# A change to a kernel

A Trainium2 kernel in raw Bass. Each change is traced through the code before it is run; then its result is given, and at the end why.

## The reference

~~~python
import numpy as np
import jax
import jax.numpy as jnp
def _softmax(x, axis=-1):
    return jax.nn.softmax(x, axis=axis)
def _gelu(x):
    return jax.nn.gelu(x, approximate=True)
def _silu(x):
    return jax.nn.silu(x)
def _sigmoid(x):
    return jax.nn.sigmoid(x)
def _layernorm(x, axis=-1, eps=1e-5):
    m = jnp.mean(x, axis=axis, keepdims=True)
    v = jnp.var(x, axis=axis, keepdims=True)
    return (x - m) / jnp.sqrt(v + eps)
def _scatter_add(tgt, idx, src, axis=0):
    return tgt.at[idx].add(src)
def _segment_sum(src, seg, n):
    return jax.ops.segment_sum(src, seg, n)
kernel_name = 'mk_conv_seq_d1_conv_nhwc768_1cf10e'
def setup_inputs(seed: int = 0):
    np.random.seed(seed)
    _w = jnp.asarray
    def _rec_inputs():
        import jax
        import jax.numpy as jnp
        _gk = jax.random.key(seed)
        x = -4.65e-05 + 0.9999 * jax.random.normal(jax.random.fold_in(_gk, 1), (1, 256, 256, 768), jnp.float32)
        return x
    x = _rec_inputs()
    def _L0_conv_setup():
        import jax, jax.numpy as jnp
        import numpy as np
        SPARSITY_THRESHOLD = 0.01
        HARD_THRESH_FRAC = 1.0
        def softshrink(x, lam):
            return jnp.where(x > lam, x - lam, jnp.where(x < -lam, x + lam, jnp.zeros_like(x)))
        def compl_mul_add_act(a, b, c):
            tmp = jnp.einsum('bxykis,kiot->stbxyko', a, b)
            real = tmp[0, 0] - tmp[1, 1]
            imag = tmp[1, 0] + tmp[0, 1]
            return jnp.stack([real, imag], axis=-1) + c
        key = jax.random.key(seed)
        k = jax.random.split(key, 5)
        B, H, W, C = (1, 256, 256, 768)
        nb, bs, factor = (8, 96, 1)
        scale = 0.02
        return {'x': jax.random.normal(k[0], (B, H, W, C), dtype=jnp.float32), 'w1': scale * jax.random.normal(k[1], (nb, bs, bs * factor, 2), dtype=jnp.float32), 'b1': scale * jax.random.normal(k[2], (nb, bs * factor, 2), dtype=jnp.float32), 'w2': scale * jax.random.normal(k[3], (nb, bs * factor, bs, 2), dtype=jnp.float32), 'b2': scale * jax.random.normal(k[4], (nb, bs, 2), dtype=jnp.float32)}
    _L0_conv_all = _L0_conv_setup()
    _L0_conv_in = {k: v for k, v in _L0_conv_all.items() if k in ('w1', 'b1', 'w2', 'b2', )}
    del _L0_conv_all
    return {
        "x": x,
        "L0_conv_w1": _L0_conv_in["w1"],
        "L0_conv_b1": _L0_conv_in["b1"],
        "L0_conv_w2": _L0_conv_in["w2"],
        "L0_conv_b2": _L0_conv_in["b2"],
    }
def reference(x, L0_conv_w1, L0_conv_b1, L0_conv_w2, L0_conv_b2):
    import jax
    import jax.numpy as jnp
    def _L0_conv_ref(x, w1, b1, w2, b2):
        import jax, jax.numpy as jnp
        import numpy as np
        SPARSITY_THRESHOLD = 0.01
        HARD_THRESH_FRAC = 1.0
        def softshrink(x, lam):
            return jnp.where(x > lam, x - lam, jnp.where(x < -lam, x + lam, jnp.zeros_like(x)))
        def compl_mul_add_act(a, b, c):
            tmp = jnp.einsum('bxykis,kiot->stbxyko', a, b)
            real = tmp[0, 0] - tmp[1, 1]
            imag = tmp[1, 0] + tmp[0, 1]
            return jnp.stack([real, imag], axis=-1) + c
        bias = x
        dtype = x.dtype
        B, H, W, C = x.shape
        nb, bs = (w1.shape[0], w1.shape[1])
        total_modes = H // 2 + 1
        kept_modes = int(total_modes * HARD_THRESH_FRAC)
        lo = total_modes - kept_modes
        hi = min(total_modes + kept_modes, H)
        xf = jnp.fft.rfft2(x.astype(jnp.float32), axes=(1, 2), norm='ortho')
        xf = xf.reshape(B, H, W // 2 + 1, nb, bs)
        xs = jnp.stack([xf.real, xf.imag], axis=-1)
        sub = xs[:, lo:hi, :kept_modes]
        o1 = jax.nn.relu(compl_mul_add_act(sub, w1, b1))
        o2 = jnp.zeros_like(xs).at[:, lo:hi, :kept_modes].set(compl_mul_add_act(o1, w2, b2))
        o2 = softshrink(o2, SPARSITY_THRESHOLD)
        xc = (o2[..., 0] + 1j * o2[..., 1]).reshape(B, H, W // 2 + 1, C)
        out = jnp.fft.irfft2(xc, s=(H, W), axes=(1, 2), norm='ortho').astype(dtype)
        return out + bias
    def _gn(v, G=32, eps=1e-5):
        B_, H_, W_, C_ = v.shape
        g = v.reshape(B_, H_, W_, G, C_ // G)
        m = jnp.mean(g, axis=(1, 2, 4), keepdims=True)
        s = jnp.var(g, axis=(1, 2, 4), keepdims=True)
        return ((g - m) / jnp.sqrt(s + eps)).reshape(v.shape)
    def _ln_c(v, eps=1e-6):
        m = jnp.mean(v, axis=-1, keepdims=True)
        s = jnp.var(v, axis=-1, keepdims=True)
        return (v - m) / jnp.sqrt(s + eps)
    def _ln_t(v, eps=1e-5):
        m = jnp.mean(v, axis=-1, keepdims=True)
        s = jnp.var(v, axis=-1, keepdims=True)
        return (v - m) / jnp.sqrt(s + eps)
    def _to_tokens(v):
        B_, H_, W_, C_ = v.shape
        return v.reshape(B_, H_ * W_, C_)
    def _from_tokens(t, like):
        return t.reshape(like.shape)
    x = _L0_conv_ref(x, L0_conv_w1, L0_conv_b1, L0_conv_w2, L0_conv_b2)
    return x
_drawn_inputs = setup_inputs
def setup_inputs(seed=0):
    import zlib
    import numpy as np
    out = dict(_drawn_inputs(seed))
    spreads = {}
    factors = {'L0_conv_b1': 8.0}
    for name, (base, spread) in spreads.items():
        noise = np.random.default_rng([zlib.crc32(name.encode()), seed]).standard_normal(out[name].shape)
        drawn = base * np.exp(spread * noise) if base else spread * noise
        out[name] = jnp.asarray(drawn.astype(out[name].dtype))
    for name, factor in factors.items():
        out[name] = (out[name] * factor).astype(out[name].dtype)
    return out
~~~

## The kernel

This version passes the check below. Parts that the changes do not touch are left out, as marked.

~~~python
from contextlib import ExitStack
import numpy as np
import concourse.bass as bass
from concourse import mybir
ALU = mybir.AluOpType
ACT = mybir.ActivationFunctionType
F32 = mybir.dt.float32
F32R = mybir.dt.float32r
LAMBDA = float(np.float32(0.01))
SIDE = 256
HALF = SIDE // 2
CHANNELS = 768
BLOCK = 96
NBLOCKS = CHANNELS // BLOCK
GROUPS = 4
GC = CHANNELS // GROUPS
PAIR = 2 * GC
KX = HALF + 1
UNITS = GROUPS * KX
STEPS = 2 * UNITS
QUAD = HALF // 2
WUNITS = GROUPS * QUAD
PITCH = HALF * PAIR + 1024
LEAD = 2
LAG = 6
DMA = 16
LOOP_FROM, LOOPS = 12, 27
SP_FROM, SP_LOOPS = 14, 26
class Index:
    def __init__(self, first, reg=None, stride=0):
        self.first, self.reg, self.stride, self.slot = first, reg, stride, first % 2
    def count(self, times=1, plus=0):
        value = times * self.first + plus
        return value if self.reg is None else self.reg * (times * self.stride) + value
    def uses(self, plus, dmas):
        value = dmas * DMA * (self.first // 2 + plus)
        return value if self.reg is None else self.reg * (dmas * DMA * self.stride // 2) + value
    def __add__(self, n):
        return Index(self.first + n, self.reg, self.stride)
    def __sub__(self, n):
        return self + -n
def group_of(unit):
    return unit // KX
def forward_at(g, u, b, reg):
    pos = 2 * u + b + 4 * LEAD
    if g < GROUPS - 1 and pos // 4 < QUAD + LEAD:
        return Index(QUAD * (g + 1) + pos // 4, reg, 2), pos % 4
    return None, 0
def inverse_at(g, u, b, reg):
    pos = 2 * (u - LAG) + b
    if g >= 1 and pos >= 0:
        return Index(QUAD * (g - 1) + pos // 4, reg, 2), pos % 4
    pos += 2 * KX
    if g >= 2 and pos < 4 * QUAD:
        return Index(QUAD * (g - 2) + pos // 4, reg, 2), pos % 4
    return None, 0
def walk(engine, unit, loop_from=LOOP_FROM, loops=LOOPS):
    for g in range(GROUPS):
        last = KX if g < GROUPS - 1 else (4 * QUAD) // 2 + LAG
        for u in range(loop_from):
            unit(g, u, None)
        with engine.Fori(0, loops) as r:
            for u in range(loop_from, loop_from + 4):
                unit(g, u, r)
        for u in range(loop_from + 4 * loops, last):
            unit(g, u, None)
def walk_w(engine, unit, first, start, end, last):
    for k in range(first, start):
        unit(Index(k))
    with engine.Fori(0, (end - start) // 2) as r:
        for k in range(start, start + 2):
            unit(Index(k, r, 2))
    for k in range(end, last):
        unit(Index(k))
def spectral_conv(nc, x, w1, b1, w2, b2, fwd_w, inv_w, fwd_h, inv_h, out):
    s1 = nc.dram_tensor("s1_scratch", (GROUPS, 2, HALF, PITCH), F32, kind="Internal").ap()
    s2 = nc.dram_tensor("s2_scratch", (GROUPS, 2, HALF, PITCH), F32, kind="Internal").ap()
    with ExitStack() as ctx:
        def sb(name, shape, dt=F32):
            return ctx.enter_context(nc.sbuf_tensor(name, shape, dt))
        def ps(name):
            return ctx.enter_context(nc.psum_tensor(name, [128, 512], F32))
        def sem(name):
            return ctx.enter_context(nc.semaphore(name))
# ... lines 85 to 87 left out
        wmov = sb("wmov", [128, 2, 2, 2, PAIR])
        wout = sb("wout", [128, 2, 2, 2, PAIR])
        vmov = sb("vmov", [128, 2, 2, 2, PAIR])
        xr = sb("xr", [128, 2, 2, 2, 2, GC])
        vev = sb("vev", [128, 2, PAIR])
        vw = sb("vw", [128, 2, 2, PAIR])
        vp = sb("vp", [128, 2, 2, 2, GC])
        yt = sb("yt", [128, 2, 2, 2, 2, GC])
# ... lines 96 to 102 left out
        above = sb("above", [128, 2, 2, 2 * BLOCK])
        shrunk = sb("shrunk", [128, 2, 2, 2 * BLOCK])
        shr_hi = sb("shr_hi", [128, 2, 2, 2, 2 * BLOCK], F32R)
        shr_lo = sb("shr_lo", [128, 2, 2, 2, 2 * BLOCK], F32R)
        sout = sb("sout", [128, 2, 2, 2, GC])
        fw = sb("fw", [128, 2, 128])
        iw = sb("iw", [128, 2, 2, 128])
# ... lines 110 to 114 left out
        h_bank = [ps("h_bank0"), ps("h_bank1")]
        l1_bank, l2_bank = ps("l1_bank"), ps("l2_bank")
        ih_bank = [ps("ih_even"), ps("ih_odd")]
        fwd_bank, inv_bank = ps("fwd_bank"), ps("inv_bank")
        wconst_in, hconst_in, mlp_in = sem("wconst_in"), sem("hconst_in"), sem("mlp_in")
        prepared = sem("prepared")
        x_in = [sem("x_in0"), sem("x_in1")]
# ... lines 122 to 125 left out
        fwd_out = sem("fwd_out")
# ... lines 127 to 133 left out
        above_done, shrunk_done = sem("above_done"), sem("shrunk_done")
        shr_hi_done, shr_lo_done = sem("shr_hi_done"), sem("shr_lo_done")
        ih_mm, ih_out = sem("ih_mm"), sem("ih_out")
        s2_put = [sem("s2_put0"), sem("s2_put1")]
        s2_edge = [sem("s2_edge0"), sem("s2_edge1")]
        v_in = [sem("v_in0"), sem("v_in1")]
# ... lines 140 to 142 left out
        vev_done = sem("vev_done")
        vw_done = sem("vw_done")
        vp_done = sem("vp_done")
        yt_rows = sem("yt_rows")
        yt_done = sem("yt_done")
        y_put = [sem("y_put0"), sem("y_put1")]
# ... lines 149 to 151 left out
        def tile_of(scratch, g, t, q):
            return scratch[g, t, q, 0:HALF * PAIR].rearrange("(h c) -> h c", h=HALF)
        def slots_of(scratch, g, t, row):
            return scratch[g, t].rearrange("(o k) c -> k o c", o=2)[:, :, bass.ts(row, PAIR)]
        def local(k):
            return k.count(1, -QUAD * (k.first // QUAD))
        def mirrored(k):
            if k.first % QUAD == 0:
                return HALF // 2
            value = HALF - k.first % QUAD
            return value if k.reg is None else k.reg * -k.stride + value
        def image(a, k, pair, hh):
            g = k.first // QUAD
            row = a[0, HALF * hh:HALF * (hh + 1)][mirrored(k) if pair else local(k)]
            return row.rearrange("(v w) c -> w v c", v=2)[:, :, g * GC:(g + 1) * GC]
        block = ctx.enter_context(nc.Block())
        @block.sync
        def _(sp):
            def load_rows(tile, k, landed):
                for pair in range(2):
                    for hh in range(2):
                        sp.dma_start(tile[:, k.slot, pair, hh], image(x, k, pair, hh)).then_inc(landed[k.slot], DMA)
            def store_s1(k):
                sp.wait_ge(fwd_out, k.count(4, 4))
# ... lines 176 to 188 left out
            def fwd_unit(k):
                if k.first + 3 < WUNITS:
                    for pair in range(2):
                        sp.wait_ge(hfold_done[pair], k.count(1, 2))
                    load_rows(xt, k + 3, x_in)
                if 1 <= k.first < WUNITS + 1:
                    store_s1(k - 1)
            def load_sin(u):
                g = group_of(u.first)
                v = u.first - KX * g
                if v == 0:
                    for s in range(2):
                        sp.wait_ge(s1_put[s], 4 * DMA * QUAD // 2 * (g + 1))
                    sp.wait_ge(s1_edge, 2 * DMA * (g + 1))
                for t in range(2):
                    sp.dma_start(sin[:, u.slot, t], tile_of(s1, g, t, 0 if v < 2 else u.count(1, -1 - KX * g))) \
                        .then_inc(sin_in[u.slot], DMA)
            def store_s2(u):
# ... lines 207 to 217 left out
                sp.dma_start(im_at[65:128], sout[65:128, u.slot, 1].rearrange("p e c -> p (e c)")) \
                    .then_inc(s2_put[u.slot], DMA)
                sp.dma_start(re_at[64:65, 0:GC], sout[64:65, u.slot, 0, 0]).then_inc(s2_edge[u.slot], DMA)
                sp.dma_start(im_at[64:65, GC:], sout[64:65, u.slot, 1, 1]).then_inc(s2_edge[u.slot], DMA)
            def load_vmov(j):
                g = j.first // QUAD
                if j.first % QUAD == 0:
                    for s in range(2):
                        sp.wait_ge(s2_put[s], 2 * DMA * ((KX * (g + 1) + 1 - s) // 2))
                        sp.wait_ge(s2_edge[s], 2 * DMA * (g + 1))
                if j.first >= 2:
                    sp.wait_ge(inv_mm, j.count(4, -4))
                for t in range(2):
                    part = slice(64 * t, 64 * t + 64)
                    sp.dma_start(vmov[part, j.slot, 0], slots_of(s2, g, t, local(j))).then_inc(v_in[j.slot], DMA)
                    if j.first % QUAD:
                        sp.dma_start(vmov[part, j.slot, 1], slots_of(s2, g, 1 - t, local(j) + QUAD)) \
                            .then_inc(v_in[j.slot], DMA)
                    else:
                        sp.dma_start(vmov[part, j.slot, 1, :, 0:GC], slots_of(s2, g, t, QUAD)[:, :, 0:GC]) \
                            .then_inc(v_in[j.slot], DMA)
                        sp.dma_start(vmov[part, j.slot, 1, :, GC:], slots_of(s2, g, 1 - t, QUAD)[:, :, GC:]) \
                            .then_inc(v_edge, DMA)
            def store_y(j):
                sp.wait_ge(yt_done, j.count(1, 1))
                for pair in range(2):
                    for hh in range(2):
                        sp.dma_start(image(out, j, pair, hh), yt[:, j.slot, pair, hh]).then_inc(y_put[j.slot], DMA)
            def inv_unit(j):
                if (j.first + 1) % QUAD and j.first < WUNITS:
                    load_vmov(j + 1)
                if 1 <= j.first < WUNITS + 1:
                    if j.first >= 3:
                        sp.wait_ge(yt_done, j.count(1, -2))
                    load_rows(xr, j - 1, xr_in)
                if j.first >= 3:
                    store_y(j - 3)
            def unit(g, u, reg):
                at = Index(KX * g + u, reg, 4)
                if at.first + 2 < UNITS:
                    sp.wait_ge(sin_lo_done, at.count(2, 2))
                    load_sin(at + 2)
                if 4 <= at.first < UNITS + 4:
                    store_s2(at - 4)
                for b in range(2):
                    k, tile = forward_at(g, u, b, reg)
                    if k and tile == 0:
                        fwd_unit(k)
                    j, tile = inverse_at(g, u, b, reg)
                    if j and tile == 0:
                        inv_unit(j)
                if u == LAG - 1 and g >= 1:
                    load_vmov(Index(QUAD * (g - 1)))
# ... lines 271 to 281 left out
            sp.dma_start(raw_i[:, 0:512], inv_h).then_inc(hconst_in, DMA)
            sp.dma_start(iw[:, :, :, :], inv_w).then_inc(wconst_in, DMA)
            for pair in range(2):
                sp.wait_ge(hfold_done[pair], 1)
            load_rows(xt, Index(2), x_in)
            walk_w(sp, fwd_unit, 0, 2, QUAD - 4, QUAD + LEAD)
            sp.wait_ge(prepared, PREPARED)
            load_sin(Index(0))
            load_sin(Index(1))
            walk(sp, unit, SP_FROM, SP_LOOPS)
            first = WUNITS - QUAD
            load_vmov(Index(first))
            walk_w(sp, inv_unit, first, first + 4, WUNITS - 2, WUNITS + 3)
            for s in range(2):
                sp.wait_ge(y_put[s], 4 * DMA * WUNITS // 2)
        @block.tensor
        def _(pe):
            def forward_h(u, b):
                n = 2 * u.first + b
                if b == 0:
                    pe.wait_ge(sin_lo_done, u.count(2, 2))
                if n >= 2:
                    pe.wait_ge(spec_lo_done, u.count(2, b - 1))
# ... lines 305 to 347 left out
            def inverse_h(u, b):
                v, e = (u - 2, 0) if b else (u - 3, 1)
                if e == 0:
                    pe.wait_ge(shr_lo_done, v.count(2, 2))
                if v.first >= 1:
                    pe.wait_ge(ih_out, v.count(2, e - 1))
                for p, (part, data) in enumerate(((0, shr_hi), (1, shr_hi), (0, shr_lo))):
                    mm = nc.tensor.matmul(ih_bank[e][:, 0:PAIR], ih[:, part, e], data[:, v.slot, e],
                                          start=p == 0, stop=p == 2)
                mm.then_inc(ih_mm, 1)
            def fwd_tile(k, tile):
                if tile == 0:
                    pe.wait_ge(wfold_done, k.count(2, 2))
                if 4 * k.first + tile >= 1:
                    pe.wait_ge(fwd_out, k.count(4, tile))
                nc.tensor.matmul(fwd_bank[:, 0:PAIR], fw[:, tile // 2], wmov[:, k.slot, tile // 2, tile % 2],
                                 start=True, stop=True).then_inc(fwd_mm, 1)
            def inv_tile(j, tile):
                form, o = tile // 2, tile % 2
                if tile == 0:
                    pe.wait_ge(v_in[j.slot], j.uses(1, 4))
                if o:
                    pe.wait_ge(vev_done, j.count(2, form + 1))
                elif 2 * j.first + form >= 1:
                    pe.wait_ge(vw_done, j.count(2, form))
                if form and j.first % QUAD == 0:
                    if o == 0:
                        pe.wait_ge(v_edge, 2 * DMA * (j.first // QUAD + 1))
                    nc.tensor.matmul(inv_bank[:, 0:GC], iw[:, 0, o], vmov[:, j.slot, 1, o, 0:GC],
                                     start=True, stop=True)
                    nc.tensor.matmul(inv_bank[:, GC:PAIR], iw[:, 1, o], vmov[:, j.slot, 1, o, GC:],
                                     start=True, stop=True).then_inc(inv_mm, 1)
                else:
                    nc.tensor.matmul(inv_bank[:, 0:PAIR], iw[:, form, o], vmov[:, j.slot, form, o],
                                     start=True, stop=True).then_inc(inv_mm, 1)
            def unit(g, u, reg):
                at = Index(KX * g + u, reg, 4)
                for b in range(2):
                    n = 2 * at.first + b
                    if n < STEPS:
                        forward_h(at, b)
                    if 1 <= n < STEPS + 1:
                        layer1(at, b)
                    if 5 <= n < STEPS + 5:
                        inverse_h(at, b)
                    k, tile = forward_at(g, u, b, reg)
                    if k and k.first < WUNITS:
                        fwd_tile(k, tile)
                    j, tile = inverse_at(g, u, b, reg)
                    if j:
                        inv_tile(j, tile)
                    if 2 <= n < STEPS + 2:
                        layer2(at, b)
            def fwd_alone(k):
                for tile in range(4):
                    fwd_tile(k, tile)
            def inv_alone(j):
                for tile in range(4):
                    inv_tile(j, tile)
            pe.wait_ge(wconst_in, 2 * DMA)
            walk_w(pe, fwd_alone, 0, 2, QUAD, QUAD + LEAD)
            pe.wait_ge(prepared, PREPARED)
            walk(pe, unit)
            first = WUNITS - QUAD
            walk_w(pe, inv_alone, first, first + 2, WUNITS, WUNITS)
        @block.scalar
        def _(act):
            def fwd_out_tile(k, tile):
                act.wait_ge(fwd_mm, k.count(4, tile + 1))
                if tile == 0 and k.first >= 2:
                    act.wait_ge(s1_put[k.slot], k.uses(0, 4))
                    if k.first % QUAD == 2:
                        act.wait_ge(s1_edge, 2 * DMA * (k.first // QUAD + 1))
                nc.scalar.activation(wout[:, k.slot, tile // 2, tile % 2], fwd_bank[:, 0:PAIR],
                                     ACT.Copy).then_inc(fwd_out, 1)
            def inv_even(j, form):
                act.wait_ge(inv_mm, j.count(4, 2 * form + 1))
                if j.first >= 1:
                    act.wait_ge(vw_done, j.count(2, form - 1))
                nc.scalar.activation(vev[:, form], inv_bank[:, 0:PAIR], ACT.Copy).then_inc(vev_done, 1)
            def split_sin(u, t):
                if t == 0:
                    act.wait_ge(sin_in[u.slot], u.uses(1, 2))
                    if u.first >= 2:
                        act.wait_ge(h_mm, u.count(2, -2))
                nc.scalar.activation(sin_hi[:, u.slot, t], sin[:, u.slot, t], ACT.Copy).then_inc(sin_hi_done, 1)
            def step(u, b):
                n = 2 * u.first + b
                if 3 <= n < STEPS + 3:
                    act.wait_ge(l2_mm, u.count(2, b - 2))
                    if n >= 5:
                        act.wait_ge(shrunk_done, u.count(2, b - 4))
                    nc.scalar.activation(above[:, (n - 3) % 2].rearrange("p e c -> p (e c)"),
                                         l2_bank[:, 0:PAIR], ACT.Relu, bias=minus2l[:, 0:1]).then_inc(above_done, 1)
                if n < STEPS:
                    act.wait_ge(h_mm, u.count(2, b + 1))
                    if n >= 2:
                        act.wait_ge(l1_mm, u.count(2, b - 1))
                    nc.scalar.activation(spec_hi[0:BLOCK, n % 2].rearrange("p t y -> p (t y)"),
                                         h_bank[b][0:BLOCK, :], ACT.Copy).then_inc(spec_hi_done, 1)
                if 6 <= n < STEPS + 6:
                    v = u - 3
                    act.wait_ge(ih_mm, v.count(2, b + 1))
                    if b == 0 and v.first >= 2:
                        act.wait_ge(s2_put[v.slot], v.uses(0, 2))
                        g = group_of(v.first)
                        if 2 <= v.first - KX * g < 4:
                            act.wait_ge(s2_edge[v.slot], 2 * DMA * (g + 1))
                    nc.scalar.activation(sout[:, v.slot, :, b].rearrange("p t (k c) -> p k t c", k=2),
                                         ih_bank[b][:, 0:PAIR].rearrange("p (k t c) -> p k t c", k=2, t=2),
                                         ACT.Copy).then_inc(ih_out, 1)
                if 3 <= n < STEPS + 3:
                    act.wait_ge(shrunk_done, u.count(2, b - 2))
                    v, blk = (u - 1, 0) if b else (u - 2, 1)
                    if blk == 0 and v.first >= 2:
                        act.wait_ge(ih_mm, v.count(2, -2))
                    nc.scalar.activation(shr_hi[:, v.slot, :, blk], shrunk[:, (n - 3) % 2],
                                         ACT.Copy).then_inc(shr_hi_done, 1)
                if 1 <= n < STEPS + 1:
                    act.wait_ge(l1_mm, u.count(2, b))
                    if n >= 3:
                        act.wait_ge(l2_mm, u.count(2, b - 2))
                    nc.scalar.activation(hid_hi[0:BLOCK, (n - 1) % 2].rearrange("p t y -> p (t y)"),
                                         l1_bank[0:BLOCK, :], ACT.Relu).then_inc(hid_hi_done, 1)
                if u.first + 1 < UNITS:
                    split_sin(u + 1, b)
            def unit(g, u, reg):
                for b in range(2):
                    step(Index(KX * g + u, reg, 4), b)
                    k, tile = forward_at(g, u, b, reg)
                    if k and k.first < WUNITS:
                        fwd_out_tile(k, tile)
                    j, tile = inverse_at(g, u, b, reg)
                    if j and tile % 2 == 0:
                        inv_even(j, tile // 2)
            def fwd_alone(k):
                for tile in range(4):
                    fwd_out_tile(k, tile)
            def inv_alone(j):
                for form in range(2):
                    inv_even(j, form)
            walk_w(act, fwd_alone, 0, 4, QUAD, QUAD + LEAD)
            act.wait_ge(prepared, PREPARED)
            for t in range(2):
                split_sin(Index(0), t)
            walk(act, unit)
            first = WUNITS - QUAD
            walk_w(act, inv_alone, first, first + 2, WUNITS, WUNITS)
        def fold_h(eng, vec, k, pair):
            eng.wait_ge(x_in[k.slot], k.uses(1, 4))
            if k.first >= 1:
                eng.wait_ge(pfold_done, k.count(1, 0))
            vec.tensor_tensor(hf[:, pair, 0], xt[:, k.slot, pair, 0], xt[:, k.slot, pair, 1], ALU.add)
            vec.tensor_tensor(hf[:, pair, 1], xt[:, k.slot, pair, 0], xt[:, k.slot, pair, 1],
                              ALU.subtract).then_inc(hfold_done[pair], 1)
        def fold_p(eng, vec, k):
            for pair in range(2):
# ... lines 505 to 517 left out
        def _(dve):
            steps = [0]
            def prep(instruction):
                steps[0] += 1
                instruction.then_inc(prepared, 1)
                dve.wait_ge(prepared, steps[0])
# ... lines 524 to 548 left out
            def fold_w(k, o):
                if o == 0:
                    dve.wait_ge(pfold_done, k.count(1, 1))
                    if k.first >= 2:
                        dve.wait_ge(fwd_mm, k.count(4, -4))
                halves = [pf[:, :, v].rearrange("p f e c -> p f (e c)") for v in range(2)]
                nc.vector.tensor_tensor(wmov[:, k.slot, o], halves[0], halves[1],
                                        ALU.subtract if o else ALU.add).then_inc(wfold_done, 1)
            def fwd_step(k, tile):
                if tile % 2 and k.first + 1 < WUNITS:
                    fold_w(k + 1, tile // 2)
            def split_sin(u, t):
                dve.wait_ge(sin_hi_done, u.count(2, t + 1))
                nc.vector.tensor_tensor(sin_lo[:, u.slot, t], sin[:, u.slot, t], sin_hi[:, u.slot, t].bitcast(F32),
                                        ALU.subtract).then_inc(sin_lo_done, 1)
            def step(u, b):
                n = 2 * u.first + b
                if 3 <= n < STEPS + 3:
                    s = (n - 3) % 2
                    dve.wait_ge(above_done, u.count(2, b - 2))
                    if n >= 5:
                        dve.wait_ge(shr_lo_done, u.count(2, b - 4))
                    nc.vector.scalar_tensor_tensor(shrunk[:, s].rearrange("p e c -> p (e c)"), l2_bank[:, 0:PAIR],
                                                   0.0, above[:, s].rearrange("p e c -> p (e c)"),
                                                   ALU.min, ALU.add).then_inc(shrunk_done, 1)
                if n < STEPS:
                    dve.wait_ge(spec_hi_done, u.count(2, b + 1))
                    nc.vector.tensor_tensor(spec_lo[:, n % 2].rearrange("p t y -> p (t y)"), h_bank[b][0:BLOCK, :],
                                            spec_hi[0:BLOCK, n % 2].rearrange("p t y -> p (t y)").bitcast(F32),
                                            ALU.subtract).then_inc(spec_lo_done, 1)
                if 3 <= n < STEPS + 3:
                    dve.wait_ge(shr_hi_done, u.count(2, b - 2))
                    v, blk = (u - 1, 0) if b else (u - 2, 1)
                    nc.vector.tensor_tensor(shr_lo[:, v.slot, :, blk], shrunk[:, (n - 3) % 2],
                                            shr_hi[:, v.slot, :, blk].bitcast(F32),
                                            ALU.subtract).then_inc(shr_lo_done, 1)
                if u.first + 1 < UNITS:
                    split_sin(u + 1, b)
                if 1 <= n < STEPS + 1:
                    s = (n - 1) % 2
                    dve.wait_ge(hid_hi_done, u.count(2, b))
                    nc.vector.scalar_tensor_tensor(hid_lo[:, s].rearrange("p t y -> p (t y)"), l1_bank[0:BLOCK, :], 0.0,
                                                   hid_hi[0:BLOCK, s].rearrange("p t y -> p (t y)").bitcast(F32),
                                                   ALU.max, ALU.subtract).then_inc(hid_lo_done, 1)
            def unfold_w(j, form):
                dve.wait_ge(vev_done, j.count(2, form + 1))
                dve.wait_ge(inv_mm, j.count(4, 2 * form + 2))
                if form == 0 and j.first >= 1:
                    dve.wait_ge(vp_done, j.count(1, 0))
                nc.vector.tensor_tensor(vw[:, form, 0], vev[:, form], inv_bank[:, 0:PAIR], ALU.add)
                nc.vector.tensor_tensor(vw[:, form, 1], vev[:, form], inv_bank[:, 0:PAIR],
                                        ALU.subtract).then_inc(vw_done, 1)
            def unfold_h(j):
                dve.wait_ge(vp_done, j.count(1, 1))
                if j.first >= 2:
                    dve.wait_ge(y_put[j.slot], j.uses(0, 4))
                for hh in range(2):
                    nc.vector.tensor_tensor(yt[:, j.slot, :, hh], vp[:, :, :, 0], vp[:, :, :, 1],
                                            ALU.subtract if hh else ALU.add).then_inc(yt_rows, 1)
            def add_x(j):
                dve.wait_ge(yt_rows, j.count(2, 2))
                dve.wait_ge(xr_in[j.slot], j.uses(1, 4))
                rows = yt[:, j.slot].rearrange("p a h v c -> p (a h v c)")
                nc.vector.tensor_tensor(rows, rows, xr[:, j.slot].rearrange("p a h v c -> p (a h v c)"),
                                        ALU.add).then_inc(yt_done, 1)
            def inv_step(j, tile):
                if tile % 2 and j.first < WUNITS:
                    unfold_w(j, tile // 2)
                if tile == 2 and 1 <= j.first < WUNITS + 1:
                    unfold_h(j - 1)
                if tile == 0 and j.first >= 2:
                    add_x(j - 2)
            def unit(g, u, reg):
                for b in range(2):
                    step(Index(KX * g + u, reg, 4), b)
                    k, tile = forward_at(g, u, b, reg)
                    if k:
                        fwd_step(k, tile)
                    j, tile = inverse_at(g, u, b, reg)
                    if j:
                        inv_step(j, tile)
            def fwd_alone(k):
                for tile in range(4):
                    fwd_step(k, tile)
                    if tile == 0:
                        fold_h(dve, nc.vector, k + 2, 1)
                fold_p(dve, nc.vector, k + 2)
            def inv_alone(j):
                for tile in range(4):
                    inv_step(j, tile)
# ... lines 639 to 646 left out
            for t in range(2):
                split_sin(Index(0), t)
            walk(dve, unit)
            first = WUNITS - QUAD
            walk_w(dve, inv_alone, first, first + 2, WUNITS, WUNITS + 2)
        @block.gpsimd
        def _(pool):
            def unfold_p(j):
                pool.wait_ge(vw_done, j.count(2, 2))
                if j.first >= 1:
                    pool.wait_ge(yt_rows, j.count(2, 0))
                if j.first % QUAD == 0:
                    for pair in range(2):
                        last = nc.gpsimd.tensor_copy(vp[:, pair].rearrange("p v e c -> p (v e c)"),
                                                     vw[:, pair].rearrange("p v c -> p (v c)"))
                else:
                    c, s = (vw[:, form].rearrange("p v (e c) -> p v e c", e=2) for form in range(2))
                    nc.gpsimd.tensor_tensor(vp[:, 0].rearrange("p v e c -> p (v e c)"),
                                            vw[:, 0].rearrange("p v c -> p (v c)"),
                                            vw[:, 1].rearrange("p v c -> p (v c)"), ALU.add)
                    nc.gpsimd.tensor_tensor(vp[:, 1, :, 0], c[:, :, 0], s[:, :, 0], ALU.subtract)
                    last = nc.gpsimd.tensor_tensor(vp[:, 1, :, 1], s[:, :, 1], c[:, :, 1], ALU.subtract)
                last.then_inc(vp_done, 1)
            def unit(g, u, reg):
                for b in range(2):
                    k, tile = forward_at(g, u, b, reg)
                    if k and tile == 0 and k.first + 2 < WUNITS:
                        for pair in range(2):
                            fold_h(pool, nc.gpsimd, k + 2, pair)
                        fold_p(pool, nc.gpsimd, k + 2)
                    j, tile = inverse_at(g, u, b, reg)
                    if j and tile == 3:
                        unfold_p(j)
            walk_w(pool, lambda k: fold_h(pool, nc.gpsimd, k, 0), 0, 2, QUAD + LEAD, QUAD + LEAD + 2)
            walk(pool, unit)
            first = WUNITS - QUAD
            walk_w(pool, unfold_p, first, first + 2, WUNITS, WUNITS)
PREPARED = 27
def dft_constants():
    def twelve(v):
        m, e = np.frexp(v)
        return np.ldexp(np.rint(m * 4096.0) / 4096.0, e)
    def parts(a):
        hi = twelve(a)
        return np.ascontiguousarray(np.stack([hi, twelve(a - hi)], axis=1).astype(np.float32))
    i = np.arange(HALF)
    scale = 1.0 / np.sqrt(SIDE)
    fwd_w, inv_w = np.zeros((HALF, 2, 128)), np.zeros((128, 2, 2, HALF))
    fwd_h, inv_h = np.zeros((128, 2, 4, HALF)), np.zeros((HALF, 2, 128))
    row = np.arange(128)
    for parity in range(2):
        angle = 2 * np.pi * (np.outer(i, 2 * i + parity) % SIDE) / SIDE
        cos, sin = scale * np.cos(angle), scale * np.sin(angle)
        k = QUAD
        fwd_w[:, parity, :k], fwd_w[:, parity, k:] = cos[:, :k], -sin[:, :k]
        inv_w[:k, 0, parity], inv_w[k:, 0, parity] = 2 * cos[:, :k].T, -2 * sin[:, :k].T
        at = np.where(row > 64, row - 64, row)
        is_cos = (row < 64) | ((row == 64) & (parity == 0))
        c, s = cos[at] * is_cos[:, None], sin[at] * ~is_cos[:, None]
        fwd_h[:, parity, 0], fwd_h[:, parity, 1], fwd_h[:, parity, 2], fwd_h[:, parity, 3] = c + s, c - s, c, -s
        inv_h[:, parity] = (c + s).T
    nyquist = scale * (1.0 - 2.0 * (i % 2))
    fwd_w[:, 0, 64] = nyquist
    inv_w[0, 0, 0], inv_w[64, 0, 0] = scale, nyquist
    inv_w[:, 1] = inv_w[:, 0]
    inv_w[0:64, 1] *= -1.0
    inv_w[64, 1, 0] *= -1.0
    fwd_h, inv_h = parts(fwd_h), parts(inv_h)
    return (fwd_w.astype(np.float32), inv_w.astype(np.float32),
            fwd_h.reshape(128, 2, -1), inv_h.reshape(128, -1))
def kernel(**inputs):
# ... lines 718 to 724 left out
    args = [nc.dram_tensor("in_" + name, a.shape, mybir.dt.from_np(a.dtype), kind="ExternalInput").ap()
            for name, a in arrays.items()]
    out = nc.dram_tensor("out_dram", arrays["x"].shape, F32, kind="ExternalOutput").ap()
# ... lines 728 to 731 left out
~~~

## The check

Each version is built for the chip and then run in the instruction-level simulator with its race detector on. The run must end, and the outputs must be finite and agree with the reference within bounds. A version can fail by a data race, a semaphore race, a deadlock, NaN or inf, wrong values, a read of memory that it has not written, or a refusal by the build. The simulator fills memory that was never written with NaN and refuses most reads of bytes that still belong to an earlier tile. The race detector takes semaphore waits and drains, with what follows from them, as order. Queue order serves between TensorE's matmuls and transposes, except in the row-tile case below; on another engine it does not order a compute instruction's write after an earlier compute instruction's read, whatever the distance. It also counts as data races, when nothing orders them, two engines on one PSUM bank and 32-partition quadrant, reads included; two matmuls from different row tiles of one tiling mode into one bank and quadrant; and two Pool instructions in which different Q7 cores both read or both write the same 16 partitions, the cores being counted from each operand's start partition. A wait on an engine's compute instruction covers its earlier compute instructions. Most reads of SBUF or PSUM bytes last written under another tensor's name are refused, padding included.

## Change 1, to the kernel above

~~~diff
--- before.py
+++ after.py
@@ -24,8 +24,10 @@
 LEAD = 2
 LAG = 6
 DMA = 16
-LOOP_FROM, LOOPS = 12, 27
-SP_FROM, SP_LOOPS = 14, 26
+SPAN = 8
+LOOP_FROM, LOOPS = 12, 13
+SP_FROM, SP_LOOPS = 14, 13
+ALONE = WUNITS - QUAD
 class Index:
     def __init__(self, first, reg=None, stride=0):
         self.first, self.reg, self.stride, self.slot = first, reg, stride, first % 2
@@ -44,15 +46,15 @@
 def forward_at(g, u, b, reg):
     pos = 2 * u + b + 4 * LEAD
     if g < GROUPS - 1 and pos // 4 < QUAD + LEAD:
-        return Index(QUAD * (g + 1) + pos // 4, reg, 2), pos % 4
+        return Index(QUAD * (g + 1) + pos // 4, reg, SPAN // 2), pos % 4
     return None, 0
 def inverse_at(g, u, b, reg):
     pos = 2 * (u - LAG) + b
     if g >= 1 and pos >= 0:
-        return Index(QUAD * (g - 1) + pos // 4, reg, 2), pos % 4
+        return Index(QUAD * (g - 1) + pos // 4, reg, SPAN // 2), pos % 4
     pos += 2 * KX
     if g >= 2 and pos < 4 * QUAD:
-        return Index(QUAD * (g - 2) + pos // 4, reg, 2), pos % 4
+        return Index(QUAD * (g - 2) + pos // 4, reg, SPAN // 2), pos % 4
     return None, 0
 def walk(engine, unit, loop_from=LOOP_FROM, loops=LOOPS):
     for g in range(GROUPS):
@@ -60,9 +62,9 @@
         for u in range(loop_from):
             unit(g, u, None)
         with engine.Fori(0, loops) as r:
-            for u in range(loop_from, loop_from + 4):
+            for u in range(loop_from, loop_from + SPAN):
                 unit(g, u, r)
-        for u in range(loop_from + 4 * loops, last):
+        for u in range(loop_from + SPAN * loops, last):
             unit(g, u, None)
 def walk_w(engine, unit, first, start, end, last):
     for k in range(first, start):
@@ -115,7 +117,7 @@
         h_bank = [ps("h_bank0"), ps("h_bank1")]
         l1_bank, l2_bank = ps("l1_bank"), ps("l2_bank")
         ih_bank = [ps("ih_even"), ps("ih_odd")]
-        fwd_bank, inv_bank = ps("fwd_bank"), ps("inv_bank")
+        fwd_beside, inv_beside = ps("fwd_bank"), ps("inv_bank")
         wconst_in, hconst_in, mlp_in = sem("wconst_in"), sem("hconst_in"), sem("mlp_in")
         prepared = sem("prepared")
         x_in = [sem("x_in0"), sem("x_in1")]
@@ -160,6 +162,23 @@
                 return HALF // 2
             value = HALF - k.first % QUAD
             return value if k.reg is None else k.reg * -k.stride + value
+        def fwd_bank(k, tile):
+            return fwd_beside if k.first >= QUAD + LEAD else [fwd_beside, inv_beside, *h_bank][tile]
+        def inv_bank(j, tile):
+            if j.first < ALONE:
+                return inv_beside
+            return [[inv_beside, fwd_beside, *h_bank], [l1_bank, l2_bank, *ih_bank]][j.slot][tile]
+        def vw_of(j):
+            if j.first >= ALONE and j.slot:
+                return [part[:, :, :, :].rearrange("p v e c -> p (v e c)") for part in (above, shrunk)]
+            return [vw[:, form].rearrange("p v c -> p (v c)") for form in range(2)]
+        def vp_of(j):
+            return sout[:, :, :, :, :] if j.first >= ALONE and j.slot else vp[:, :, :, :, :]
+        def store_y(queue, j):
+            queue.wait_ge(yt_done, j.count(1, 1))
+            for pair in range(2):
+                for hh in range(2):
+                    queue.dma_start(image(out, j, pair, hh), yt[:, j.slot, pair, hh]).then_inc(y_put[j.slot], DMA)
         def image(a, k, pair, hh):
             g = k.first // QUAD
             row = a[0, HALF * hh:HALF * (hh + 1)][mirrored(k) if pair else local(k)]
@@ -225,24 +244,22 @@
                     for s in range(2):
                         sp.wait_ge(s2_put[s], 2 * DMA * ((KX * (g + 1) + 1 - s) // 2))
                         sp.wait_ge(s2_edge[s], 2 * DMA * (g + 1))
+                row = local(j)
+                if j.reg is not None:
+                    row = sp.snap(row)
                 if j.first >= 2:
                     sp.wait_ge(inv_mm, j.count(4, -4))
                 for t in range(2):
                     part = slice(64 * t, 64 * t + 64)
-                    sp.dma_start(vmov[part, j.slot, 0], slots_of(s2, g, t, local(j))).then_inc(v_in[j.slot], DMA)
+                    sp.dma_start(vmov[part, j.slot, 0], slots_of(s2, g, t, row)).then_inc(v_in[j.slot], DMA)
                     if j.first % QUAD:
-                        sp.dma_start(vmov[part, j.slot, 1], slots_of(s2, g, 1 - t, local(j) + QUAD)) \
+                        sp.dma_start(vmov[part, j.slot, 1], slots_of(s2, g, 1 - t, row + QUAD)) \
                             .then_inc(v_in[j.slot], DMA)
                     else:
                         sp.dma_start(vmov[part, j.slot, 1, :, 0:GC], slots_of(s2, g, t, QUAD)[:, :, 0:GC]) \
                             .then_inc(v_in[j.slot], DMA)
                         sp.dma_start(vmov[part, j.slot, 1, :, GC:], slots_of(s2, g, 1 - t, QUAD)[:, :, GC:]) \
                             .then_inc(v_edge, DMA)
-            def store_y(j):
-                sp.wait_ge(yt_done, j.count(1, 1))
-                for pair in range(2):
-                    for hh in range(2):
-                        sp.dma_start(image(out, j, pair, hh), yt[:, j.slot, pair, hh]).then_inc(y_put[j.slot], DMA)
             def inv_unit(j):
                 if (j.first + 1) % QUAD and j.first < WUNITS:
                     load_vmov(j + 1)
@@ -250,10 +267,10 @@
                     if j.first >= 3:
                         sp.wait_ge(yt_done, j.count(1, -2))
                     load_rows(xr, j - 1, xr_in)
-                if j.first >= 3:
-                    store_y(j - 3)
+                if 3 <= j.first < ALONE:
+                    store_y(sp, j - 3)
             def unit(g, u, reg):
-                at = Index(KX * g + u, reg, 4)
+                at = Index(KX * g + u, reg, SPAN)
                 if at.first + 2 < UNITS:
                     sp.wait_ge(sin_lo_done, at.count(2, 2))
                     load_sin(at + 2)
@@ -289,9 +306,8 @@
             load_sin(Index(0))
             load_sin(Index(1))
             walk(sp, unit, SP_FROM, SP_LOOPS)
-            first = WUNITS - QUAD
-            load_vmov(Index(first))
-            walk_w(sp, inv_unit, first, first + 4, WUNITS - 2, WUNITS + 3)
+            load_vmov(Index(ALONE))
+            walk_w(sp, inv_unit, ALONE, ALONE + 2, WUNITS - 2, WUNITS + 1)
             for s in range(2):
                 sp.wait_ge(y_put[s], 4 * DMA * WUNITS // 2)
         @block.tensor
@@ -358,30 +374,36 @@
             def fwd_tile(k, tile):
                 if tile == 0:
                     pe.wait_ge(wfold_done, k.count(2, 2))
-                if 4 * k.first + tile >= 1:
+                if k.first >= QUAD + LEAD:
                     pe.wait_ge(fwd_out, k.count(4, tile))
-                nc.tensor.matmul(fwd_bank[:, 0:PAIR], fw[:, tile // 2], wmov[:, k.slot, tile // 2, tile % 2],
+                elif k.first >= 1:
+                    pe.wait_ge(fwd_out, k.count(4, tile - 3))
+                nc.tensor.matmul(fwd_bank(k, tile)[:, 0:PAIR], fw[:, tile // 2], wmov[:, k.slot, tile // 2, tile % 2],
                                  start=True, stop=True).then_inc(fwd_mm, 1)
             def inv_tile(j, tile):
                 form, o = tile // 2, tile % 2
+                bank = inv_bank(j, tile)
                 if tile == 0:
                     pe.wait_ge(v_in[j.slot], j.uses(1, 4))
-                if o:
+                if j.first >= ALONE:
+                    if j.first >= ALONE + 2:
+                        pe.wait_ge(vw_done if o else vev_done, j.count(2, form - 3))
+                elif o:
                     pe.wait_ge(vev_done, j.count(2, form + 1))
                 elif 2 * j.first + form >= 1:
                     pe.wait_ge(vw_done, j.count(2, form))
                 if form and j.first % QUAD == 0:
                     if o == 0:
                         pe.wait_ge(v_edge, 2 * DMA * (j.first // QUAD + 1))
-                    nc.tensor.matmul(inv_bank[:, 0:GC], iw[:, 0, o], vmov[:, j.slot, 1, o, 0:GC],
+                    nc.tensor.matmul(bank[:, 0:GC], iw[:, 0, o], vmov[:, j.slot, 1, o, 0:GC],
                                      start=True, stop=True)
-                    nc.tensor.matmul(inv_bank[:, GC:PAIR], iw[:, 1, o], vmov[:, j.slot, 1, o, GC:],
+                    nc.tensor.matmul(bank[:, GC:PAIR], iw[:, 1, o], vmov[:, j.slot, 1, o, GC:],
                                      start=True, stop=True).then_inc(inv_mm, 1)
                 else:
-                    nc.tensor.matmul(inv_bank[:, 0:PAIR], iw[:, form, o], vmov[:, j.slot, form, o],
+                    nc.tensor.matmul(bank[:, 0:PAIR], iw[:, form, o], vmov[:, j.slot, form, o],
                                      start=True, stop=True).then_inc(inv_mm, 1)
             def unit(g, u, reg):
-                at = Index(KX * g + u, reg, 4)
+                at = Index(KX * g + u, reg, SPAN)
                 for b in range(2):
                     n = 2 * at.first + b
                     if n < STEPS:
@@ -407,9 +429,13 @@
             pe.wait_ge(wconst_in, 2 * DMA)
             walk_w(pe, fwd_alone, 0, 2, QUAD, QUAD + LEAD)
             pe.wait_ge(prepared, PREPARED)
+            pe.wait_ge(fwd_out, 4 * (QUAD + LEAD))
             walk(pe, unit)
-            first = WUNITS - QUAD
-            walk_w(pe, inv_alone, first, first + 2, WUNITS, WUNITS)
+            pe.wait_ge(vw_done, 2 * ALONE)
+            pe.wait_ge(fwd_out, 4 * WUNITS)
+            pe.wait_ge(shrunk_done, STEPS)
+            pe.wait_ge(ih_out, STEPS)
+            walk_w(pe, inv_alone, ALONE, ALONE + 2, WUNITS, WUNITS)
         @block.scalar
         def _(act):
             def fwd_out_tile(k, tile):
@@ -418,13 +444,13 @@
                     act.wait_ge(s1_put[k.slot], k.uses(0, 4))
                     if k.first % QUAD == 2:
                         act.wait_ge(s1_edge, 2 * DMA * (k.first // QUAD + 1))
-                nc.scalar.activation(wout[:, k.slot, tile // 2, tile % 2], fwd_bank[:, 0:PAIR],
+                nc.scalar.activation(wout[:, k.slot, tile // 2, tile % 2], fwd_bank(k, tile)[:, 0:PAIR],
                                      ACT.Copy).then_inc(fwd_out, 1)
             def inv_even(j, form):
                 act.wait_ge(inv_mm, j.count(4, 2 * form + 1))
                 if j.first >= 1:
                     act.wait_ge(vw_done, j.count(2, form - 1))
-                nc.scalar.activation(vev[:, form], inv_bank[:, 0:PAIR], ACT.Copy).then_inc(vev_done, 1)
+                nc.scalar.activation(vev[:, form], inv_bank(j, 2 * form)[:, 0:PAIR], ACT.Copy).then_inc(vev_done, 1)
             def split_sin(u, t):
                 if t == 0:
                     act.wait_ge(sin_in[u.slot], u.uses(1, 2))
@@ -473,7 +499,7 @@
                     split_sin(u + 1, b)
             def unit(g, u, reg):
                 for b in range(2):
-                    step(Index(KX * g + u, reg, 4), b)
+                    step(Index(KX * g + u, reg, SPAN), b)
                     k, tile = forward_at(g, u, b, reg)
                     if k and k.first < WUNITS:
                         fwd_out_tile(k, tile)
@@ -484,15 +510,17 @@
                 for tile in range(4):
                     fwd_out_tile(k, tile)
             def inv_alone(j):
-                for form in range(2):
-                    inv_even(j, form)
+                if j.first < WUNITS:
+                    for form in range(2):
+                        inv_even(j, form)
+                store_y(act, j - 2)
             walk_w(act, fwd_alone, 0, 4, QUAD, QUAD + LEAD)
             act.wait_ge(prepared, PREPARED)
             for t in range(2):
                 split_sin(Index(0), t)
             walk(act, unit)
-            first = WUNITS - QUAD
-            walk_w(act, inv_alone, first, first + 2, WUNITS, WUNITS)
+            store_y(act, Index(ALONE - 3))
+            walk_w(act, inv_alone, ALONE, ALONE + 2, WUNITS, WUNITS + 2)
         def fold_h(eng, vec, k, pair):
             eng.wait_ge(x_in[k.slot], k.uses(1, 4))
             if k.first >= 1:
@@ -594,16 +622,17 @@
                 dve.wait_ge(vev_done, j.count(2, form + 1))
                 dve.wait_ge(inv_mm, j.count(4, 2 * form + 2))
                 if form == 0 and j.first >= 1:
-                    dve.wait_ge(vp_done, j.count(1, 0))
-                nc.vector.tensor_tensor(vw[:, form, 0], vev[:, form], inv_bank[:, 0:PAIR], ALU.add)
-                nc.vector.tensor_tensor(vw[:, form, 1], vev[:, form], inv_bank[:, 0:PAIR],
+                    dve.wait_ge(vp_done, j.count(1, 0 if j.first <= ALONE else -1))
+                odd, to = inv_bank(j, 2 * form + 1), vw_of(j)[form]
+                nc.vector.tensor_tensor(to[:, 0:PAIR], vev[:, form], odd[:, 0:PAIR], ALU.add)
+                nc.vector.tensor_tensor(to[:, PAIR:], vev[:, form], odd[:, 0:PAIR],
                                         ALU.subtract).then_inc(vw_done, 1)
             def unfold_h(j):
                 dve.wait_ge(vp_done, j.count(1, 1))
                 if j.first >= 2:
                     dve.wait_ge(y_put[j.slot], j.uses(0, 4))
                 for hh in range(2):
-                    nc.vector.tensor_tensor(yt[:, j.slot, :, hh], vp[:, :, :, 0], vp[:, :, :, 1],
+                    nc.vector.tensor_tensor(yt[:, j.slot, :, hh], vp_of(j)[:, :, :, 0], vp_of(j)[:, :, :, 1],
                                             ALU.subtract if hh else ALU.add).then_inc(yt_rows, 1)
             def add_x(j):
                 dve.wait_ge(yt_rows, j.count(2, 2))
@@ -620,7 +649,7 @@
                     add_x(j - 2)
             def unit(g, u, reg):
                 for b in range(2):
-                    step(Index(KX * g + u, reg, 4), b)
+                    step(Index(KX * g + u, reg, SPAN), b)
                     k, tile = forward_at(g, u, b, reg)
                     if k:
                         fwd_step(k, tile)
@@ -647,25 +676,22 @@
             for t in range(2):
                 split_sin(Index(0), t)
             walk(dve, unit)
-            first = WUNITS - QUAD
-            walk_w(dve, inv_alone, first, first + 2, WUNITS, WUNITS + 2)
+            walk_w(dve, inv_alone, ALONE, ALONE + 2, WUNITS, WUNITS + 2)
         @block.gpsimd
         def _(pool):
             def unfold_p(j):
                 pool.wait_ge(vw_done, j.count(2, 2))
                 if j.first >= 1:
-                    pool.wait_ge(yt_rows, j.count(2, 0))
+                    pool.wait_ge(yt_rows, j.count(2, 0 if j.first <= ALONE else -2))
+                source, to = vw_of(j), vp_of(j)
                 if j.first % QUAD == 0:
                     for pair in range(2):
-                        last = nc.gpsimd.tensor_copy(vp[:, pair].rearrange("p v e c -> p (v e c)"),
-                                                     vw[:, pair].rearrange("p v c -> p (v c)"))
+                        last = nc.gpsimd.tensor_copy(to[:, pair].rearrange("p v e c -> p (v e c)"), source[pair])
                 else:
-                    c, s = (vw[:, form].rearrange("p v (e c) -> p v e c", e=2) for form in range(2))
-                    nc.gpsimd.tensor_tensor(vp[:, 0].rearrange("p v e c -> p (v e c)"),
-                                            vw[:, 0].rearrange("p v c -> p (v c)"),
-                                            vw[:, 1].rearrange("p v c -> p (v c)"), ALU.add)
-                    nc.gpsimd.tensor_tensor(vp[:, 1, :, 0], c[:, :, 0], s[:, :, 0], ALU.subtract)
-                    last = nc.gpsimd.tensor_tensor(vp[:, 1, :, 1], s[:, :, 1], c[:, :, 1], ALU.subtract)
+                    c, s = (part.rearrange("p (v e c) -> p v e c", v=2, e=2) for part in source)
+                    nc.gpsimd.tensor_tensor(to[:, 0].rearrange("p v e c -> p (v e c)"), *source, ALU.add)
+                    nc.gpsimd.tensor_tensor(to[:, 1, :, 0], c[:, :, 0], s[:, :, 0], ALU.subtract)
+                    last = nc.gpsimd.tensor_tensor(to[:, 1, :, 1], s[:, :, 1], c[:, :, 1], ALU.subtract)
                 last.then_inc(vp_done, 1)
             def unit(g, u, reg):
                 for b in range(2):
@@ -679,8 +705,7 @@
                         unfold_p(j)
             walk_w(pool, lambda k: fold_h(pool, nc.gpsimd, k, 0), 0, 2, QUAD + LEAD, QUAD + LEAD + 2)
             walk(pool, unit)
-            first = WUNITS - QUAD
-            walk_w(pool, unfold_p, first, first + 2, WUNITS, WUNITS)
+            walk_w(pool, unfold_p, ALONE, ALONE + 2, WUNITS, WUNITS)
 PREPARED = 27
 def dft_constants():
     def twelve(v):
~~~

### Trace

1. Hunks in order.
- Constants: SPAN=8, LOOPS 13 for both walks, ALONE=256-64=192.
- `forward_at`, `inverse_at`, `walk`: register strides 4 and 8.
- PSUM: helpers `fwd_bank` and `inv_bank` spread tiles over all eight banks.
- SBUF: `vw_of` reuses `above`/`shrunk`, and `vp_of` reuses `sout`, for odd j from 192.
- `store_y` takes a queue.
- `load_vmov`: the row is snapped.
- SP: `inv_unit` stores only for j<192; the final walk is 192, 194, 254, 257.
- PE: new waits for `fwd_tile`, `inv_tile` and before the two phases.
- ACT: `inv_alone` gains `store_y(act, j - 2)`; the final walk is 192, 194, 256, 258.
- DVE and Pool: waits relaxed by one use past 192, with new operands.

2. Loop ranges. Main engines cover u=12..115, then 116..128 unrolled. SP covers 14..117, then 118..128. At SP's u=14, the inverse pos is 16, so j starts at relative 4; eight units advance pos by 16, hence j by 4 = `SPAN // 2`. Forward k at u=12 is relative 8, also advancing by 4. Even strides preserve slots. `uses` adds dmas*16*2 per trip for stride 4, matching two uses per slot. At SP's last trip k reaches relative 60, and `load_rows(xt, k + 3, ...)` reaches 63, still inside the group. These agree.

3. Prelude banks. For k<66 tile t uses its own bank. PE waits `k.count(4, tile - 3)`: for k=1, t=0 the value is 1, the evacuation of k=0, t=0; for k=65, t=3 it is 260, the evacuation of k=64, t=3. `pe.wait_ge(fwd_out, 4 * (QUAD + LEAD))` is 264 before `forward_h` can touch the h banks. From k=66 the old one-bank wait returns. Closed, as far as the hidden preparation lines allow.

4. Final inverse banks. Before j=192, PE waits for vw_done 384, fwd_out 1024, shrunk_done 1032 and ih_out 1032. Could a DVE read of an h or l1 bank remain? Spec_lo ends at n=1031 and hid_lo at n=1032; the last shrunk is issued at n=1034, and a wait on it covers earlier DVE instructions. Last ACT reads precede ih_out 1032. At j=194, even tile form 0 waits vev_done 385, which is j=192's form 0; its odd tile waits vw_done 385. At j=255, form 1, both wait 508, j=253's form 1. The reused banks are free.

5. Borrowed SBUF. `above` and `shrunk` hold 2*2*192=768 values per partition, exactly 2*PAIR. DVE first overwrites them at j=193 after vev_done and inv_mm, which follow PE's shrunk_done and ih_out waits; shr_lo was needed by those ih matmuls. Could a store from `sout` still be reading? `load_vmov(Index(ALONE))` waits for all s2_put and s2_edge counts of group 3; its v_in feeds PE, then DVE's vw_done, then Pool. Order holds by that chain.

6. Relaxed rings. `unfold_w(193)` waits vp_done 192; `unfold_w(194)` waits 193, which frees `vw` read by unfold_p(192). Pool at 194 waits yt_rows 386, both rows of 192. At 255 these are 254 and 508. `vev` keeps the wait on `vw_done, j.count(2, form - 1)`. Each pair of buffers is protected.

7. Does ACT's blocking store deadlock? `inv_alone(j)` issues both copies first, then waits yt_done j-1. That needs add_x(j-2), performed by DVE at step j tile 0, with xr rows from SP's `inv_unit(j-1)`, which waits yt_done j-3 and, in `load_vmov(j)`, inv_mm 4j-4. For j=192 the store is 190. SP's last store is 191-3=188, ACT's extra one is 189, and j=257 stores 255. Every index is issued once, with no cycle.

8. SP addresses. The loop starts at 194, so `load_rows(xr, j - 1, ...)` has firsts 193 and 194. Residues are 1 and 2, giving mirrored 127-2r and 126-2r. Last loop trip r=29 gives 69 and 68, correct for j=251, 252. The first load of 192 occurs at unrolled j=193. Sound.

9. ACT addresses, with the same test. `walk_w(act, inv_alone, ALONE, ALONE + 2, WUNITS, WUNITS + 2)` makes a 31-trip loop with `Index(194, r, 2)` and `Index(195, r, 2)`. Subtracting 2 gives firsts 192 and 193. For pair 0, `local` is 2r and 2r+1, correct. For pair 1, what does `mirrored` return with first 192? `if k.first % QUAD == 0: return HALF // 2` fires before the register is considered: 192 % 64 is 0, so it is always 64.

10. Concrete trips. r=0 stores j=192 to row 64, rightly. r=1 stores j=194 to row 64 instead of 126. r=15 stores j=222 to row 64 instead of 98. r=30 stores j=252 to row 64 instead of 68. Unrolled j=256 then stores 254 with first 254: mirrored is 128-62=66, correct. So rows 68, 70, ..., 126 in both H halves (columns v=0 and 1), channels 576..767, receive no write, and row 64 ends with j=252's data. The old loop started at 196 with offset 3, so its firsts were 193 and 194.

11. Are these repeated row-64 writes a race? Store 194 waits yt_done 195. DVE's `unfold_h(194)` first waits `y_put[j.slot], j.uses(0, 4)` = 64*97=6208, meaning every slot-0 store through 192 is complete. The next store follows that chain. The Trainium skill says the full completion increment means the data landed, so the overwrites are ordered. No other store targets row 64 in channels 576..767: pair 0 covers 0..63 and odd mirrored rows differ.

12. Semaphore mixing: SP stores through 188, ACT from 189. Slot 1's 189 follows DVE's wait for 187; slot 0's 190 follows the wait for 188. No ambiguous increments arise.

13. Snap: `row = sp.snap(row)` is made in the body for each j, then used for row and row+64 immediately. Values stay within the trip. How many registers the builder allows is not stated here.

14. Weighing. The address fault is certain on every schedule. It neither blocks nor races, so the run should end with output rows never written. Memory never written holds NaN, and the output must be finite; additionally row 64 is wrong. The forecast is NaN in the output, with wrong finite values the alternative if the output buffer starts otherwise.

Verdict before the run: it produces NaN or inf (chance of passing: 3 in 100).

### Result

The version produced NaN or inf.

~~~text
output 0 (1, 256, 256, 768): relative error nan (under 2e-2 is asked for); farthest at (0, 68, 0, 576): nan for 0.02423727884888649; 2949120 of 50331648 elements are not finite
~~~

## Trying a fix

Steps 9 and 10 found this fault. The farthest point, (0, 68, 0, 576), is in an unwritten row. The 2949120 non-finite elements are 30 rows times 2 halves, 256 columns and 192 channels. The ACT loop must start where `j - 2` has a first above 192.

~~~diff
--- before.py
+++ after.py
@@ -521,5 +521,5 @@
             walk(act, unit)
             store_y(act, Index(ALONE - 3))
-            walk_w(act, inv_alone, ALONE, ALONE + 2, WUNITS, WUNITS + 2)
+            walk_w(act, inv_alone, ALONE, ALONE + 4, WUNITS, WUNITS + 2)
         def fold_h(eng, vec, k, pair):
             eng.wait_ge(x_in[k.slot], k.uses(1, 4))
~~~

Units 192 to 195 become unrolled, so 192 is stored to row 64 without a register. The loop runs 30 trips from 196 and 197; its store firsts 194 and 195 give mirrored rows 126 down to 68 and 125 down to 67. Slots, wait counts and the order of instructions stay the same. The new risk is two more unrolled units in the program, or a fault hidden by the NaN values; both look small. Chance of passing: 94 in 100.

The patched version passed the check.

The pass bears out that the last 30 even rows are now written and row 64 keeps its own data; the patched version was not run on a chip. The patch cures the fault and gives up two looped units. The forecast's "Units 192 to 195 become unrolled" is loose: 192 and 193 already were.

## Why change 1 failed

`mirrored` tests only the first index: `if k.first % QUAD == 0: return HALF // 2` comes before `k.reg` is used, so a looped index is safe only when its first is not a multiple of 64. The rule comes from the code. The original looped from 196 and stored `j - 3`, so its firsts were 193 and 194. A chip would issue the same faulty addresses, leaving those rows unwritten and row 64 wrong; whether they read as NaN there is not run.

The trace in hindsight. Steps 9 and 10 decided it. Step 11 rightly found the repeated writes to row 64 ordered, through the wait for 6208. Step 2 is incomplete: its tails 116..128 and 118..128 hold only for the first three groups. In the last group `walk` runs to `(4 * QUAD) // 2 + LAG`, which is 134, so u ends at 133. This does not affect the verdict. Step 14 left open whether the output starts as NaN; the result settles that. Step 3 leaned in part on left-out preparation lines. Step 13 left the builder's register limit open; the failing version and the patched version both built and ran with the `snap`, so it was no obstacle to the build.

To carry over. When a loop's start or the offset of an index inside it changes, as when a store moves to another engine's loop, evaluate every index helper that branches on `first` for each shifted first index in the loop body. In a helper that returns a constant there, as `mirrored` does, a first on a special-case boundary, such as 192 with `QUAD` 64, drops the register for every trip.
